# A change to a kernel

A Trainium2 kernel in raw Bass. Each change is traced through the code before it is run; then its result is given, and at the end why.

## The inputs

From the reference program:

~~~python
kernel_name = 'mk_lm_tower_d1_tok_ids2048_r4_0bc050'
~~~

The reference program's inputs, by name, type and shape:

~~~text
x: int32 [4, 512]
L0_tok_Wq: float32 [4, 512, 128]
L0_tok_Wk: float32 [4, 512, 128]
L0_attn_wq: float32 [512, 512]
L0_attn_wk: float32 [64, 512]
L0_attn_wv: float32 [64, 512]
L0_attn_wo: float32 [512, 512]
L0_attn_bq: float32 [512]
L0_attn_bk: float32 [64]
L0_attn_bv: float32 [64]
L0_ffn_ln1_w: float32 [512]
L0_ffn_ln2_w: float32 [512]
L0_ffn_wq: float32 [512, 2048]
L0_ffn_wk: float32 [512, 512]
L0_ffn_wv: float32 [512, 512]
L0_ffn_wo: float32 [2048, 512]
L0_ffn_qnorm_w: float32 [2048]
L0_ffn_knorm_w: float32 [512]
L0_ffn_router_w: float32 [512, 8]
L0_ffn_router_bias: float32 [8]
L0_ffn_wg: float32 [8, 512, 256]
L0_ffn_wu: float32 [8, 512, 256]
L0_ffn_wd: float32 [8, 256, 512]
~~~

## The kernel

This version passes the check below. Parts that the changes do not touch are left out, as marked.

~~~python
from contextlib import ExitStack
import concourse.bass as bass
import numpy as np
from concourse import mybir
F32 = mybir.dt.float32
F32R = mybir.dt.float32r
I32 = mybir.dt.int32
ALU = mybir.AluOpType
ACT = mybir.ActivationFunctionType
AX_X = mybir.AxisListType.X
P = 128
BATCH, SEQ, D = 4, 512, 512
# ... lines 13 to 20 left out
    def sb(self, name, shape, dt=F32):
        return self.ctx.enter_context(self.nc.sbuf_tensor(f"{self.stage}_{name}", shape, dt))
# ... lines 23 to 31 left out
def token_stage(nc, H, const, tok_w, ids_dram, pe_dram, iota_dram):
# ... lines 33 to 38 left out
    with ExitStack() as ctx:
# ... lines 40 to 68 left out
        w_in, w_hi, w_lo, w_now = m.sem("w_in"), m.sem("w_hi"), m.sem("w_lo"), m.sem("w_now")
# ... lines 70 to 74 left out
        waited = m.sem("waited")
# ... lines 76 to 84 left out
        def _(sp):
# ... lines 86 to 88 left out
            sp.dma_start(W[:], tok_w.rearrange("l (t p) n -> p l t n", p=P)).then_inc(w_in, 16)
        @block.gpsimd
        def _(pool):
            pool.wait_ge(w_in, 16)
            pool.tensor_copy(W_h[:].bitcast(F32R), W[:]).then_inc(w_hi, 1)
            pool.wait_ge(w_hi, 1)
            pool.tensor_tensor(W_l[:], W[:], W_h[:], ALU.subtract).then_inc(w_lo, 1)
            for t in range(TILES):
                pool.wait_ge(enc_hi, t + 1)
                pool.tensor_tensor(E_l[:, t], H[:, t], E_h[:, t].bitcast(F32), ALU.subtract).then_inc(enc_lo, 1)
            pool.wait_ge(w_lo, 1)
            with pool.Fori(0, TOK_LAYERS) as l:
# ... lines 101 to 103 left out
                for u in range(U):
# ... lines 105 to 107 left out
                    pool.tensor_tensor(E_l[:, t], H[:, t], E_h[:, t].bitcast(F32), ALU.subtract).then_inc(enc_lo, 1)
        @block.tensor
        def _(pe):
            pe.wait_ge(const_ready, 32)
            def transposes(l, b):
                pe.wait_ge(enc, l * U + QT * (b + 1))
                for t in range(DT):
                    x = b * (DT + 2) + t
                    pe.wait_ge(x_lo, l * X + older(x))
                    for j in range(QT):
                        mm = pe.transpose(X_bank[x % 2][:, bass.ts(j, P)], H[:, b * QT + j, bass.ts(t, P)], ident[:])
                    mm.then_inc(x_done, 1)
            def projections(l, b):
                if b == 0:
                    pe.wait_ge(w_now, l * 2 + 2)
                for r in range(2):
                    x = b * (DT + 2) + DT + r
                    pe.wait_ge(x_lo, l * X + b * (DT + 2) + DT)
                    for t in range(DT):
                        c = bass.ts(r, TOK_DQK)
# ... lines 128 to 130 left out
            def score(l, u):
# ... lines 132 to 135 left out
                product(pe, S_bank[u % 2][:, 0:n], (QK_h[b % 2][:, 0, bass.ts(q, P)], QK_l[b % 2][:, 0, bass.ts(q, P)]),
                        (QK_h[b % 2][:, 1, 0:n], QK_l[b % 2][:, 1, 0:n]), True, True).then_inc(s_done, 1)
            def turn(l, u):
# ... lines 139 to 141 left out
                for k in range(q + 1):
                    mm = pe.transpose(T_bank[u % 2][:, bass.ts(k, P)], Pr[u % 2][:, bass.ts(k, P)], ident[:])
                mm.then_inc(pt_done, 1)
            def apply(l, u):
# ... lines 146 to 149 left out
                for k in range(q + 1):
                    mm = product(pe, O_bank[u % 2][:], (PT_h[u % 2][:, bass.ts(k, P)], PT_l[u % 2][:, bass.ts(k, P)]),
# ... lines 152 to 168 left out
        def _(act):
            for t in range(TILES):
                act.wait_ge(enc, t + 1)
                act.copy(E_h[:, t], H[:, t]).then_inc(enc_hi, 1)
            def take(l, x):
# ... lines 174 to 176 left out
                act.copy(to, X_bank[x % 2][:]).then_inc(x_hi, 1)
# ... lines 178 to 184 left out
            def turned(l, u):
# ... lines 186 to 189 left out
                act.copy(PT_h[u % 2][:, 0:n], T_bank[u % 2][:, 0:n]).then_inc(pt_hi, 1)
            def encoded(l, u):
                b, q = unit(u)
                act.wait_ge(enc, l * U + TILES + u + 1)
                act.copy(E_h[:, b * QT + q], H[:, b * QT + q]).then_inc(enc_hi, 1)
# ... lines 195 to 211 left out
        def _(dve):
# ... lines 213 to 220 left out
            def take(l, x):
# ... lines 222 to 225 left out
                dve.tensor_tensor(lo, X_bank[x % 2][:], h.bitcast(F32), ALU.subtract).then_inc(x_lo, 1)
# ... lines 227 to 235 left out
            def turned(l, u):
# ... lines 237 to 241 left out
                dve.tensor_tensor(PT_l[u % 2][:, 0:n], T_bank[u % 2][:, 0:n], PT_h[u % 2][:, 0:n].bitcast(F32),
                                  ALU.subtract).then_inc(pt_lo, 1)
# ... lines 244 to 265 left out
def attn_project(nc, H, const, Q_jobs, K_jobs, V_jobs, w_dram, b_dram, cos_dram, sin_dram):
    HQ, HKV, DH = 16, 2, 32
    ROT = (HQ + HKV) * DH
    N = ROT + HKV * DH
    NQ = HQ * DH
    EPS = 1e-5
    ident, _, const_ready = const
    with ExitStack() as ctx:
# ... lines 274 to 294 left out
        w_in, tabs_in, w_hi, w_lo = m.sem("w_in"), m.sem("tabs_in"), m.sem("w_hi"), m.sem("w_lo")
# ... lines 296 to 298 left out
        waited = m.sem("waited")
# ... lines 300 to 303 left out
        def _(sp):
            sp.dma_start(W[:], w_dram.rearrange("(t p) n -> p t n", p=P)).then_inc(w_in, 16)
# ... lines 306 to 309 left out
        def _(pool):
            pool.wait_ge(w_in, 16)
            pool.wait_ge(w_hi, 1)
            pool.tensor_tensor(W_l[:], W[:], W_h[:].bitcast(F32), ALU.subtract).then_inc(w_lo, 1)
            pool.wait_ge(tabs_in, 48)
            def turn(b, j):
# ... lines 316 to 319 left out
                for half in range(2):
                    sn = sin[:, j, bass.ts(half, DH // 2)].unsqueeze(1).to_broadcast([P, HQ + HKV, DH // 2])
# ... lines 322 to 326 left out
        def _(pe):
            pe.wait_ge(const_ready, 32)
            def transposes(b, j):
                pe.wait_ge(ln, b * (4 * QT) + 4 * j + 4)
                pe.wait_ge(xt_lo, b * QT + older(j))
                for t in range(DT):
                    mm = pe.transpose(X_bank[j % 2][:, bass.ts(t, P)], XN[j % 2][:, bass.ts(t, P)], ident[:])
                mm.then_inc(xt_done, 1)
            def products(b, j):
                pe.wait_ge(xt_lo, b * QT + j + 1)
                pe.wait_ge(biased, b * (3 * QT) + 3 * older(j))
                for bank, lo, hi, done in ((Q_bank, 0, NQ, q_done), (KV_bank, NQ, N, kv_done)):
                    for t in range(DT):
                        mm = product(pe, bank[j % 2][:, 0:hi - lo], (XT_h[j % 2][:, bass.ts(t, P)], XT_l[j % 2][:, bass.ts(t, P)]),
                                     (W_h[:, t, lo:hi], W_l[:, t, lo:hi]), t == 0, t == DT - 1)
                    mm.then_inc(done, 1)
            pe.wait_ge(w_lo, 1)
# ... lines 344 to 350 left out
        def _(act):
            act.wait_ge(w_in, 16)
            act.copy(W_h[:], W[:]).then_inc(w_hi, 1)
            act.wait_ge(eps_ok, 1)
            with act.Fori(0, BATCH) as b:
                for j in range(QT):
# ... lines 357 to 360 left out
                    act.copy(XT_h[j % 2][:], X_bank[j % 2][:]).then_inc(xt_hi, 1)
        @block.vector
        def _(dve):
            dve.memset(eps[:], EPS).then_inc(eps_ok, 1)
            dve.wait_ge(tabs_in, 48)
            def normalise(b, j):
# ... lines 367 to 377 left out
                dve.tensor_scalar(XN[j % 2][:], H[:, t].rearrange("p o d -> p (o d)"), mv[:, 0:1], rstd[:, 0:1],
                                  ALU.subtract, ALU.mult).then_inc(ln, 1)
            def lower(b, j):
                dve.wait_ge(xt_hi, b * QT + j + 1)
                dve.tensor_tensor(XT_l[j % 2][:], X_bank[j % 2][:], XT_h[j % 2][:].bitcast(F32), ALU.subtract).then_inc(xt_lo, 1)
            def rotate(b, j):
                jobs = bass.ds(b * HKV, HKV)
                by_job = lambda x: x.rearrange("p (g c) -> p g c", g=HKV)
                cs = cos[:, j].unsqueeze(1).to_broadcast([P, HQ + HKV, DH])
# ... lines 387 to 400 left out
            with dve.Fori(0, BATCH) as b:
                for s in range(QT + 1):
                    if s < QT:
                        normalise(b, s)
                        lower(b, s)
                    if s >= 1:
                        rotate(b, s - 1)
def attn_attend(nc, H, const, Q_jobs, K_jobs, V_jobs, wo_dram):
    HQ, HKV, DH = 16, 2, 32
    R = HQ // HKV
    SIDE = P // DH
    HALVES = R // SIDE
    SCALE = DH ** -0.5
    JOBS = BATCH * HKV
    U = R * QT
# ... lines 416 to 420 left out
    EVENTS = [(QT * h - 3, "q", h % R) for h in range(1, R + 1)] + [(U - 2, "k", 0)]
# ... lines 422 to 425 left out
    with ExitStack() as ctx:
        m = Stage(nc, ctx, "at")
        Wo = m.sb("Wo", [P, HQ // SIDE, D])
        Wo_h = m.sb("Wo_h", [P, HQ // SIDE, D], F32R)
        Wo_l = m.sb("Wo_l", [P, HQ // SIDE, D], F32R)
        q_in = [m.sb(f"q_in{i}", [P, QT, P]) for i in range(2)]
# ... lines 432 to 445 left out
        w_in, w_hi, w_lo = m.sem("w_in"), m.sem("w_hi"), m.sem("w_lo")
        q_ready, k_ready, v_ready = m.sem("q_ready"), m.sem("k_ready"), m.sem("v_ready")
        op_done, op_hi, op_lo = m.sem("op_done"), m.sem("op_hi"), m.sem("op_lo")
# ... lines 449 to 451 left out
        waited = m.sem("waited")
# ... lines 453 to 459 left out
        def _(sp):
            sp.dma_start(Wo[:], wo_dram.rearrange("(g p) n -> p g n", p=P)).then_inc(w_in, 16)
        @block.gpsimd
        def _(pool):
            def bring_queries(job, h):
                src = Q_jobs[:, bass.ds(job, 1), :, bass.ts(h, DH)].rearrange("p o j c -> p (o j) c")
                pool.tensor_copy(q_in[h % 2][:].rearrange("p j (r c) -> p j r c", r=SIDE),
                                 src.unsqueeze(2).to_broadcast([P, QT, SIDE, DH])).then_inc(q_ready, 1)
            def bring_keys(job):
                src = K_jobs[:, bass.ds(job, 1)].rearrange("p o j c -> p (o j) c")
                pool.tensor_copy(k_in[:].rearrange("p j (r c) -> p j r c", r=SIDE),
                                 src.unsqueeze(2).to_broadcast([P, QT, SIDE, DH])).then_inc(k_ready, 1)
            def slot(i, s):
                for e, far, what, h in events(s):
                    before = BEFORE if what == "k" else R if h == 0 else h if h >= 3 else h - 1
                    pool.wait_ge(op_done, positive((i + far) * NE + before))
                    job = i + far + (h == 0)
                    if not isinstance(job, int):
                        job = job % JOBS
                    if what == "q":
# ... lines 480 to 487 stand in the diff
            for s in range(-LEAD, 0):
                slot(0, s)
            with pool.Fori(0, JOBS) as i:
                pool.wait_ge(pv_done, i * HALVES)
                pool.tensor_copy(V[:].unsqueeze(1), V_jobs[:, bass.ds(i, 1)]).then_inc(v_ready, 1)
                for s in range(U):
                    slot(i, s)
        @block.tensor
        def _(pe):
            pe.wait_ge(const_ready, 32)
            def transposed(src):
                for j in range(QT):
                    mm = pe.transpose(X_bank[:, bass.ts(j, P)], src[:, j], ident[:])
                mm.then_inc(op_done, 1)
            def operand(i, e, what, h):
                if what == "k":
                    pe.wait_ge(k_ready, i + 2)
                else:
                    pe.wait_ge(q_ready, i * R + (h or R) + 1)
                pe.wait_ge(op_lo, i * NE + BEFORE + e)
                transposed(k_in if what == "k" else q_in[h % 2])
            def score(i, w):
                h, q = w // QT % R, QT - 1 - w % QT
                n = width(w)
                pe.wait_ge(op_lo, (i + w // U) * NE + BEFORE + h)
                pe.wait_ge(s_masked, positive(i * U + w - 1))
                pe.matmul(S_bank[w % 2][:, 0:n], Q_s[h % 2][:, bass.ts(q, P)], K_s[:, 0:n], start=True, stop=True)\
                  .then_inc(s_done, 1)
            def turn(i, w):
                pe.wait_ge(p_norm, i * U + w + 1)
                pe.wait_ge(pt_ok, positive(i * U + w - 1))
                for k in range(width(w) // P):
                    mm = pe.transpose(T_bank[w % 2][:, bass.ts(k, P)], Pr[w % 4][:, bass.ts(k, P)], ident[:])
# ... lines 521 to 531 left out
            def out(i, g, f, j):
                pe.wait_ge(o_lo, i * HALVES + f + 1)
                pe.wait_ge(added, i * HALVES * QT + max(f * QT + j - 1, 0))
                w = bass.ds(g * HALVES + f, 1)
                product(pe, Y_bank[j % 2][:], (O_h[:, bass.ts(j, P)], O_l[:, bass.ts(j, P)]),
                        (Wo_h[:, w].rearrange("p o n -> p (o n)"), Wo_l[:, w].rearrange("p o n -> p (o n)")),
                        True, True).then_inc(wo_done, 1)
            def slot(i, g, s):
                score(i, s + LEAD)
                if s + TURN >= 0:
                    turn(i, s + TURN)
                for e, far, what, h in events(s):
                    operand(i + far, e, what, h)
                if s >= 0:
                    f, at = divmod(s, SIDE * QT)
                    for k in KEY_TILES.get(at, ()):
# ... lines 548 to 558 stand in the diff
            with pe.Fori(0, BATCH) as b:
                with pe.Fori(0, HKV) as g:
                    for s in range(U):
                        slot(b * HKV + g, g, s)
        def stacked(what, h):
            return Q_s[h % 2] if what == "q" else K_s
        @block.scalar
        def _(act):
            def upper(n, what, h):
                act.wait_ge(op_done, n)
                act.copy(stacked(what, h)[:], X_bank[:]).then_inc(op_hi, 1)
            def exps(i, w):
                n = width(w)
                act.wait_ge(s_masked, i * U + w + 1)
                act.wait_ge(rden_ok, positive(i * U + w - 3))
                act.activation(Pr[w % 4][:, 0:n], Pr[w % 4][:, 0:n], ACT.Exp, bias=least[:, w % 4:w % 4 + 1],
                               scale=-1.0, accum_out=den[:, w % 4:w % 4 + 1]).then_inc(p_done, 1)
            def turned(i, w):
                r, q = w // QT % R, QT - 1 - w % QT
                act.wait_ge(pt_done, i * U + w + 1)
                act.wait_ge(pv_done, i * HALVES + max(w // (SIDE * QT) - 1, 0))
                act.copy(PT[r // SIDE][:, r % SIDE, 0:q + 1, bass.ts(q, P)], T_bank[w % 2][:, 0:P * (q + 1)].rearrange("p (k n) -> p k n", n=P))\
                   .then_inc(pt_ok, 1)
            def slot(i, s):
                if s + TURN >= 0:
                    turned(i, s + TURN)
                for e, far, what, h in events(s):
                    if what == "k":
                        act.wait_ge(s_done, (i + far) * U + U)
                    upper((i + far) * NE + BEFORE + e + 1, what, h)
                if s >= 0 and s % (SIDE * QT) == O_HI:
                    f = s // (SIDE * QT)
                    act.wait_ge(pv_done, i * HALVES + f + 1)
# ... lines 592 to 599 stand in the diff
                slot(0, s)
            with act.Fori(0, JOBS) as i:
                for s in range(U):
                    slot(i, s)
        @block.vector
        def _(dve):
            dve.wait_ge(const_ready, 32)
            def lower(n, what, h):
                dve.wait_ge(op_hi, n)
                x = stacked(what, h)
                parts = (slice(2 * DH, 4 * DH),) if what == "q" else (slice(DH, 2 * DH), slice(3 * DH, 4 * DH))
                for rows in parts:
                    last = dve.tensor_tensor(x[rows], X_bank[rows], x[rows].bitcast(F32), ALU.subtract)
                last.then_inc(op_lo, 1)
# ... lines 614 to 625 left out
                dve.reciprocal(rden[:, one], den[:, one]).then_inc(rden_ok, 1)
                dve.wait_ge(rden_ok, i * U + w + 1)
                dve.tensor_scalar(Pr[w % 4][:, 0:n], Pr[w % 4][:, 0:n], rden[:, one], None, ALU.mult).then_inc(p_norm, 1)
            def slot(i, b, s):
                mask_scores(i, s + LEAD)
                for e, far, what, h in events(s):
                    lower((i + far) * NE + BEFORE + e + 1, what, h)
                if s >= 0 and s % (SIDE * QT) == O_LO:
                    dve.wait_ge(o_hi, i * HALVES + s // (SIDE * QT) + 1)
                    dve.tensor_tensor(O_l[:], O_bank[:], O_h[:].bitcast(F32), ALU.subtract).then_inc(o_lo, 1)
                if s + LEAD - 1 >= 0:
                    normalise(i, s + LEAD - 1)
                if s > 0 and s % (SIDE * QT) - 1 in OUT_TILES:
                    j = OUT_TILES[s % (SIDE * QT) - 1]
# ... lines 640 to 647 stand in the diff
                with dve.Fori(0, HKV) as g:
                    for s in range(U):
                        slot(b * HKV + g, b, s)
def block_project(nc, H, const, h_dram, q_dram, k_dram, v_dram, w_dram, ln1_dram, norm_dram, cos_dram, sin_dram):
    HQ, HKV, DH, RD = 16, 4, 128, 64
    NQ, NK = HQ * DH, HKV * DH
    N = NQ + 2 * NK
    ROT = NQ + NK
    CH = N // D
    LN_EPS, RMS_EPS = 1e-5, 1e-6
    ORDER = (4, 0, 1, 2, 3, 5)
    ident, _, const_ready = const
    with ExitStack() as ctx:
        m = Stage(nc, ctx, "bp")
# ... lines 662 to 672 left out
        rc = m.sb("rc", [P, HQ + HKV, RD])
        rs = m.sb("rs", [P, HQ + HKV, RD])
# ... lines 675 to 682 left out
        w_in = [m.sem(f"w_in{i}") for i in range(2)]
        w_hi, w_lo, tabs_in, saved = m.sem("w_hi"), m.sem("w_lo"), m.sem("tabs_in"), m.sem("saved")
# ... lines 685 to 690 left out
        waited = m.sem("waited")
# ... lines 692 to 696 left out
        q_view = q_dram.rearrange("(b g) (j p) n -> b j p g n", b=BATCH, p=P)
# ... lines 698 to 700 left out
        def _(sp):
            for i, c in enumerate(ORDER):
                if i >= 2:
                    sp.wait_ge(w_lo, i - 1)
                sp.dma_start(W[i % 2], w_dram[:, bass.ts(c, D)].rearrange("(t p) n -> p t n", p=P)).then_inc(w_in[i % 2], 16)
# ... lines 706 to 711 left out
            with sp.Fori(0, BATCH) as b:
                for j in range(QT):
# ... lines 714 to 716 left out
                    for view, lo, hi in ((q_view, 0, NQ), (k_view, NQ, ROT), (v_view, ROT, N)):
                        sp.dma_start(view[bass.ds(b, 1), j].rearrange("o p g n -> p (o g) n"),
                                     r[:, lo:hi].rearrange("p (g n) -> p g n", g=HKV)).then_inc(stored[j % 2], 16)
# ... lines 720 to 722 left out
        def _(pool):
            for i, c in enumerate(ORDER):
                w = bass.ts(c, D)
                pool.wait_ge(w_hi, i + 1)
                pool.tensor_tensor(W_l[:, :, w], W[i % 2], W_h[:, :, w].bitcast(F32), ALU.subtract).then_inc(w_lo, 1)
            pool.wait_ge(tabs_in, 64)
            with pool.Fori(0, BATCH) as b:
                for j in range(QT):
# ... lines 731 to 734 left out
                    for half in range(2):
                        sn = sin[:, j, bass.ts(half, RD // 2)].unsqueeze(1).to_broadcast([P, HQ + HKV, RD // 2])
                        pool.tensor_tensor(o[:, :, half], x[:, :, 1 - half], sn, ALU.mult).then_inc(turned, 1)
        @block.tensor
        def _(pe):
            pe.wait_ge(const_ready, 32)
            def transposes(b, j):
                pe.wait_ge(ln, b * (7 * QT) + 7 * j + 7)
                pe.wait_ge(xt_lo, b * QT + (j - 1 if j else 0))
                for t in range(DT):
                    mm = pe.transpose(X_bank[j % 2][:, bass.ts(t, P)], XN[:, bass.ts(t, P)], ident[:])
                mm.then_inc(xt_done, 1)
            def products(b, j, again):
                pe.wait_ge(xt_lo, b * QT + j + 1)
                for i, c in enumerate(ORDER):
                    if not again:
                        pe.wait_ge(w_lo, i + 1)
# ... lines 752 to 755 left out
                    for t in range(DT):
                        mm = product(pe, C_bank[c][:], (XT_h[j % 2][:, bass.ts(t, P)], XT_l[j % 2][:, bass.ts(t, P)]),
                                     (W_h[:, t, bass.ts(c, D)], W_l[:, t, bass.ts(c, D)]), t == 0, t == DT - 1)
# ... lines 759 to 770 left out
        def _(act):
            def halve(i):
                act.wait_ge(w_in[i % 2], 16 * (i // 2 + 1))
                act.copy(W_h[:, :, bass.ts(ORDER[i], D)], W[i % 2]).then_inc(w_hi, 1)
            act.wait_ge(eps_ok, 2)
            def norms(b, j):
# ... lines 777 to 786 left out
                act.copy(XT_h[j % 2][:], X_bank[j % 2][:]).then_inc(xt_hi, 1)
            def squares(b, j):
                for i, c in enumerate(ORDER):
                    act.wait_ge(c_done, b * (CH * QT) + CH * j + i + 1)
                    if c == 5:
# ... lines 792 to 795 left out
                        act.copy(raw[j % 2][:, ROT:N], C_bank[c][:]).then_inc(v_out, 1)
# ... lines 797 to 824 left out
        def _(dve):
# ... lines 826 to 829 left out
            def norms(b, j):
# ... lines 831 to 840 left out
                dve.tensor_scalar(x, x, mv[:, 0:1], rstd[:, 0:1], ALU.subtract, ALU.mult).then_inc(ln, 1)
# ... lines 842 to 849 left out
                dve.tensor_tensor(XT_l[j % 2][:], X_bank[j % 2][:], XT_h[j % 2][:].bitcast(F32), ALU.subtract).then_inc(xt_lo, 1)
            def leave(b, j):
                r = raw[j % 2]
                dve.wait_ge(stored[j % 2], b * (16 * 3 * QT // 2) + 16 * 3 * (j // 2))
                for i, c in enumerate(ORDER[:5]):
                    w = norm[:, bass.ts(c, D)]
                    dve.wait_ge(squared, b * (5 * QT) + 5 * j + i + 1)
                    if c == 4:
# ... lines 858 to 860 left out
                        dve.scalar_tensor_tensor(out=r[:, bass.ts(c, D)], in0=C_bank[c][:], scalar=rstd[:, 3:4], in1=w,
                                                 op0=ALU.mult, op1=ALU.mult).then_inc(left, 1)
                    else:
                        dve.tensor_tensor(r[:, bass.ts(c, D)], C_bank[c][:], w, ALU.mult).then_inc(left, 1)
                dve.wait_ge(q_std, b * QT + j)
                dve.reduce_sum(ssqs[:], ssq[:], AX_X).then_inc(q_inv, 1)
                cs = cos[:, j].unsqueeze(1).to_broadcast([P, HQ + HKV, RD])
# ... lines 868 to 881 left out
            for j in range(QT):
                if j + 1 < QT:
                    norms(BATCH - 1, j + 1)
                leave(BATCH - 1, j)
def block_attend(nc, X1, const, q_dram, k_dram, v_dram, wo_dram):
    HQ, HKV, DH = 16, 4, 128
    R = HQ // HKV
    SCALE = float(DH) ** -0.5
    JOBS = BATCH * HKV
    U = R * QT
    ident, mask, const_ready = const
    LEAD, TURN = 13, 10
    APPLY = 5
    KEY_TILES = {3: (0,), 0: (1,), 1: (2, 3)}
# ... lines 896 to 901 stand in the diff
    PRIOR = (0, 1, 3, 4, 2)
    def positive(n):
# ... lines 904 to 910 stand in the diff
        k_in = m.sb("k_in", [P, QT, P])
        v_in = m.sb("v_in", [P, QT, P])
        Q_h = [m.sb(f"Q_h{i}", [P, SEQ], F32R) for i in range(2)]
        Q_l = [m.sb(f"Q_l{i}", [P, SEQ], F32R) for i in range(2)]
        K_h, K_l = m.sb("K_h", [P, SEQ], F32R), m.sb("K_l", [P, SEQ], F32R)
        V_h, V_l = m.sb("V_h", [P, QT, P], F32R), m.sb("V_l", [P, QT, P], F32R)
        Pr = [m.sb(f"Pr{i}", [P, SEQ]) for i in range(4)]
        PT_h = [m.sb(f"PT_h{i}", [P, QT, SEQ], F32R) for i in range(2)]
        PT_l = [m.sb(f"PT_l{i}", [P, QT, SEQ], F32R) for i in range(2)]
        O_h = m.sb("O_h", [P, R, SEQ], F32R)
        O_l = m.sb("O_l", [P, R, SEQ], F32R)
        least, den, rden = m.sb("least", [P, 4]), m.sb("den", [P, 4]), m.sb("rden", [P, 4])
        S_bank = [m.bank(f"S_bank{i}") for i in range(2)]
        T_bank = [m.bank(f"T_bank{i}") for i in range(2)]
# ... lines 925 to 927 left out
        w_in = [m.sem(f"w_in{i}") for i in range(2)]
        w_hi, w_lo = m.sem("w_hi"), m.sem("w_lo")
        q_loaded = [m.sem(f"q_loaded{i}") for i in range(2)]
        k_loaded, v_loaded = m.sem("k_loaded"), m.sem("v_loaded")
        v_hi, v_lo, half_applied = m.sem("v_hi"), m.sem("v_lo"), m.sem("half_applied")
        op_done, op_hi, op_lo = m.sem("op_done"), m.sem("op_hi"), m.sem("op_lo")
        s_done, s_masked, p_done, rden_ok, p_norm = m.sem("s_done"), m.sem("s_masked"), m.sem("p_done"), m.sem("rden_ok"), m.sem("p_norm")
        pt_done, pt_hi, pt_lo, pv_done = m.sem("pt_done"), m.sem("pt_hi"), m.sem("pt_lo"), m.sem("pv_done")
        o_hi, o_lo, wo_done, added = m.sem("o_hi"), m.sem("o_lo"), m.sem("wo_done"), m.sem("added")
        waited = m.sem("waited")
        block = ctx.enter_context(nc.Block())
        def width(w):
            return P * (QT - w % QT)
        def events(s):
            far, unit = divmod(s + LEAD, U)
# ... lines 943 to 957 stand in the diff
                job = i if h else i + 1
                sp.dma_start(q_in[h % 2][:], blocked(q_dram, job % JOBS, h * P, P)).then_inc(q_loaded[h % 2], 16)
            with sp.Fori(0, JOBS) as i:
                query_load(i, 0)
                query_load(i, 1)
                sp.wait_ge(op_done, i * NE + PRIOR[4])
                sp.dma_start(k_in[:], blocked(k_dram, (i + 1) % JOBS, 0, P)).then_inc(k_loaded, 16)
                sp.wait_ge(v_lo, (i + 1) * 2)
                sp.dma_start(v_in[:], blocked(v_dram, (i + 1) % JOBS, 0, P)).then_inc(v_loaded, 16)
                query_load(i, 2)
                query_load(i, 3)
            for e in range(3):
                query_load(JOBS, e)
            for loaded, n in ((k_loaded, JOBS + 1), (v_loaded, JOBS + 1), (q_loaded[0], 2 * JOBS + 2), (q_loaded[1], 2 * JOBS + 2)):
# ... lines 972 to 986 stand in the diff
        @block.tensor
        def _(pe):
            pe.wait_ge(const_ready, 32)
            def transposed(src):
                for j in range(QT):
                    mm = pe.transpose(X_bank[:, bass.ts(j, P)], src[:, j], ident[:])
                mm.then_inc(op_done, 1)
            def operand(i, e, what, h):
                if what == "k":
                    pe.wait_ge(k_loaded, i * 16 + 32)
                else:
                    pe.wait_ge(q_loaded[h % 2], i * 32 + {1: 16, 2: 32, 3: 32, 0: 48}[h])
                pe.wait_ge(op_lo, i * NE + BEFORE + e)
                transposed(k_in if what == "k" else q_in[h % 2])
            def score(i, w):
                h, q = w // QT % R, QT - 1 - w % QT
                n = width(w)
                pe.wait_ge(op_lo, (i + w // U) * NE + BEFORE + h)
                pe.wait_ge(s_masked, positive(i * U + w - 1))
                product(pe, S_bank[w % 2][:, 0:n], (Q_h[h % 2][:, bass.ts(q, P)], Q_l[h % 2][:, bass.ts(q, P)]),
                        (K_h[:, 0:n], K_l[:, 0:n]), True, True).then_inc(s_done, 1)
            def turn(i, w):
                pe.wait_ge(p_norm, i * U + w + 1)
                pe.wait_ge(pt_lo, positive(i * U + w - 1))
                for k in range(width(w) // P):
                    mm = pe.transpose(T_bank[w % 2][:, bass.ts(k, P)], Pr[w % 4][:, bass.ts(k, P)], ident[:])
                mm.then_inc(pt_done, 1)
            def apply(i, hw, k):
                if k == 0:
                    pe.wait_ge(pt_lo, i * U + QT * (hw + 1))
                    pe.wait_ge(o_lo, i * R + hw)
                if k in (0, 2):
                    pe.wait_ge(v_lo, (i + hw // R) * 2 + k // 2 + 1)
                w = slice(k * P, SEQ)
                mm = product(pe, O_bank[:, w], (V_h[:, k], V_l[:, k]), (PT_h[hw % 2][:, k, w], PT_l[hw % 2][:, k, w]),
                             k == 0, k == QT - 1)
                if k == 1:
                    mm.then_inc(half_applied, 1)
# ... lines 1025 to 1030 stand in the diff
                    w = bass.ds(g * R + h, 1)
                    mm = product(pe, Y_bank[j % 2][:], (O_h[:, h, bass.ts(j, P)], O_l[:, h, bass.ts(j, P)]),
                                 (Wo_h[:, w].rearrange("p o n -> p (o n)"), Wo_l[:, w].rearrange("p o n -> p (o n)")),
                                 h == 0, h == R - 1)
                mm.then_inc(wo_done, 1)
            def slot(i, g, s):
                score(i, s + LEAD)
                if s + TURN >= 0:
                    turn(i, s + TURN)
                for e, far, what, h in events(s):
                    operand(i + far, e, what, h)
                if s + APPLY >= 0:
                    for k in KEY_TILES.get(s % QT, ()):
# ... lines 1044 to 1057 stand in the diff
                        slot(b * HKV + g, g, s)
            for key_tile in range(1, QT):
                apply(JOBS - 1, (U - 1 + APPLY) // QT, key_tile)
        def halves(what, h):
            return (Q_h[h % 2][:], Q_l[h % 2][:]) if what == "q" else (K_h[:], K_l[:])
        @block.scalar
        def _(act):
            def upper(n, what, h):
                act.wait_ge(op_done, n)
                act.copy(halves(what, h)[0], X_bank[:]).then_inc(op_hi, 1)
            def values(i, half):
                w = bass.ts(half, QT // 2)
                act.wait_ge(v_loaded, i * 16 + 16)
                act.wait_ge(pv_done if half else half_applied, i * R)
                act.copy(V_h[:, w], v_in[:, w]).then_inc(v_hi, 1)
# ... lines 1073 to 1078 left out
            def turned(i, w):
                hw, q = w // QT, QT - 1 - w % QT
                act.wait_ge(pt_done, i * U + w + 1)
                act.wait_ge(pv_done, positive(i * R + hw - 1))
                act.copy(PT_h[hw % 2][:, 0:q + 1, bass.ts(q, P)], T_bank[w % 2][:, 0:P * (q + 1)].rearrange("p (k n) -> p k n", n=P))\
                   .then_inc(pt_hi, 1)
            def slot(i, s):
                if s + TURN >= 0:
                    turned(i, s + TURN)
                for e, far, what, h in events(s):
                    if what == "k":
                        act.wait_ge(s_done, (i + far) * U + U)
                    upper((i + far) * NE + BEFORE + e + 1, what, h)
                if s in VALUES:
                    values(i + 1, VALUES[s])
                if s + SPLIT >= 0 and (s + SPLIT) % QT == 0:
                    hw = (s + SPLIT) // QT
                    act.wait_ge(pv_done, i * R + hw + 1)
# ... lines 1097 to 1111 stand in the diff
        @block.vector
        def _(dve):
            def lower(n, what, h):
                hi, lo = halves(what, h)
                dve.wait_ge(op_hi, n)
                dve.tensor_tensor(lo, X_bank[:], hi.bitcast(F32), ALU.subtract).then_inc(op_lo, 1)
            def mask_scores(i, w):
                n = width(w)
                dve.wait_ge(s_done, i * U + w + 1)
                dve.wait_ge(pt_done, positive(i * U + w - 3))
                dve.sem_inc(waited, 1)
                dve.tensor_tensor_reduce(out=Pr[w % 4][:, 0:n], in0=S_bank[w % 2][:, 0:n], in1=mask[:, SEQ - n:SEQ],
                                         scale=-SCALE, scalar=-MASKED, op0=ALU.add, op1=ALU.min,
                                         accum_out=least[:, w % 4:w % 4 + 1]).then_inc(s_masked, 1)
            def normalise(i, w):
# ... lines 1127 to 1132 left out
            def turned(i, w):
                hw, q = w // QT, QT - 1 - w % QT
                dve.wait_ge(pt_hi, i * U + w + 1)
                to = (slice(None), slice(0, q + 1), bass.ts(q, P))
                dve.tensor_tensor(PT_l[hw % 2][to], T_bank[w % 2][:, 0:P * (q + 1)].rearrange("p (k n) -> p k n", n=P),
                                  PT_h[hw % 2][to].bitcast(F32), ALU.subtract).then_inc(pt_lo, 1)
            def slot(i, b, s):
                mask_scores(i, s + LEAD)
                if s + TURN >= 0:
                    turned(i, s + TURN)
                for e, far, what, h in events(s):
                    lower((i + far) * NE + BEFORE + e + 1, what, h)
                if s + LEAD - 1 >= 0:
                    normalise(i, s + LEAD - 1)
                if s + SPLIT >= 0 and (s + SPLIT) % QT == 0:
                    hw = (s + SPLIT) // QT
                    dve.wait_ge(o_hi, i * R + hw + 1)
                    dve.tensor_tensor(O_l[:, hw % R], O_bank[:], O_h[:, hw % R].bitcast(F32), ALU.subtract).then_inc(o_lo, 1)
                if s - 1 in OUT_TILES:
                    j = OUT_TILES[s - 1]
                    x = X1[:, bass.ds(b * QT + j, 1)].rearrange("p o d -> p (o d)")
# ... lines 1154 to 1161 stand in the diff
                with dve.Fori(0, HKV) as g:
                    for s in range(U):
                        slot(b * HKV + g, b, s)
def route(nc, H, const, h_dram, T_h, T_l, comb, ln2_dram, router_dram, rbias_dram, before_dram):
    E = 8
    TOPK = 2
    RMS_EPS = 1e-6
    ident, _, const_ready = const
    with ExitStack() as ctx:
        m = Stage(nc, ctx, "ro")
        ln2 = m.sb("ln2", [P, D])
        Wr = m.sb("Wr", [P, DT, E])
        rbias = m.sb("rbias", [P, E])
        before = m.sb("before", [P, E, E])
# ... lines 1176 to 1190 left out
        waited = m.sem("waited")
# ... lines 1192 to 1209 left out
        def _(pe):
            pe.wait_ge(const_ready, 32)
            pe.wait_ge(tabs_in, 64)
            with pe.Fori(0, BATCH) as b:
                for s in range(QT + 1):
                    if s < QT:
# ... lines 1216 to 1218 left out
                        for t in range(DT):
                            mm = pe.transpose(X_bank[j % 2][:, bass.ts(t, P)], XN[j % 2][:, bass.ts(t, P)], ident[:])
                        mm.then_inc(xt_done, 1)
                    if s >= 1:
# ... lines 1223 to 1227 left out
                        for t in range(DT):
                            mm = pe.matmul(L_bank[:, bass.ts(j, E)], XT[j % 2][:, bass.ts(t, P)], Wr[:, t], start=t == 0, stop=t == DT - 1)
                        mm.then_inc(l_done, 1)
        @block.scalar
        def _(act):
            act.wait_ge(eps_ok, 1)
            with act.Fori(0, BATCH) as b:
                for j in range(QT):
# ... lines 1236 to 1243 left out
                    act.copy(T_h[:, :, bass.ds(n * P, P)], X_bank[j % 2][:].rearrange("p (t n) -> p t n", n=P)).then_inc(xt_hi, 1)
# ... lines 1245 to 1248 left out
        def _(dve):
# ... lines 1250 to 1265 left out
            def lower(b, j):
                n = b * QT + j
                w = bass.ds(n * P, P)
                x = X_bank[j % 2][:].rearrange("p (t n) -> p t n", n=P)
                dve.wait_ge(xt_hi, n + 1)
                dve.tensor_tensor(T_l[:, :, w], x, T_h[:, :, w].bitcast(F32), ALU.subtract).then_inc(xt_lo, 1)
                dve.wait_ge(l_done, b * QT + older(j))
                dve.tensor_copy(XT[j % 2][:], X_bank[j % 2][:]).then_inc(xt_lo, 1)
# ... lines 1274 to 1303 left out
            with dve.Fori(0, BATCH) as b:
                for s in range(QT + 1):
                    if s < QT:
                        normalise(b, s)
                    if s >= 1:
                        lower(b, s - 1)
                select(b)
def experts(nc, H, T_h, T_l, comb, out, wg_dram, wu_dram, wd_dram):
    E, I = 8, 256
# ... lines 1313 to 1317 left out
    with ExitStack() as ctx:
# ... lines 1319 to 1332 left out
        w_in, wd_in = [m.sem(f"w_in{i}") for i in range(2)], m.sem("wd_in")
        w_hi, w_lo = m.sem("w_hi"), m.sem("w_lo")
        g_done, u_done, gated, acted, a_hi, a_lo = (m.sem(x) for x in ("g_done", "u_done", "gated", "acted", "a_hi", "a_lo"))
        y_done, added, stored = m.sem("y_done"), m.sem("added"), m.sem("stored")
        waited = m.sem("waited")
# ... lines 1338 to 1343 left out
        def _(sp):
            with sp.Fori(0, E + 1) as e:
                sp.wait_ge(w_lo, e * 2)
                for i, w in enumerate((wg_dram, wu_dram)):
                    sp.dma_start(Win[:, :, bass.ts(i, I)], w[bass.ds(e % E, 1)].rearrange("o (t p) i -> p (o t) i", p=P)).then_inc(w_in[i], 16)
                sp.dma_start(Wdin[:], wd_dram[bass.ds(e % E, 1)].rearrange("o (t p) n -> p (o t) n", p=P)).then_inc(wd_in, 16)
            for in_sem in (*w_in, wd_in):
                sp.wait_ge(in_sem, 16 * (E + 1))
            for c in range(CHUNKS):
                sp.wait_ge(added, (E - 1) * TILES + CT * (c + 1))
                sp.dma_start(out[bass.ts(c, 512)].rearrange("(t p) d -> p t d", p=P), H[:, bass.ts(c, CT)]).then_inc(stored, 16)
            sp.wait_ge(stored, 16 * CHUNKS)
        @block.gpsimd
        def _(pool):
            def halve(e, x):
                pool.wait_ge(w_hi, e * 2 + 1)
                pool.tensor_tensor(W_l[x][:], Win[:], W_h[x][:].bitcast(F32), ALU.subtract).then_inc(w_lo, 1)
                pool.wait_ge(w_hi, e * 2 + 2)
                pool.tensor_tensor(Wd_l[x][:], Wdin[:], Wd_h[x][:].bitcast(F32), ALU.subtract).then_inc(w_lo, 1)
            def lower(u, n):
                for i in range(IT):
                    pool.wait_ge(a_hi, n * IT + i + 1)
                    pool.tensor_tensor(A_l[u % 2][:, i], act_[i][:], A_h[u % 2][:, i].bitcast(F32), ALU.subtract).then_inc(a_lo, 1)
            halve(0, 0)
            with pool.Fori(0, E // PAIR) as k:
                for u in range(U):
                    lower(u, k * U + u)
# ... lines 1371 to 1373 left out
        def _(act):
            def halve(k, x):
                e, y = k * PAIR + x, x % PAIR
                act.wait_ge(w_in[0], e * 16 + 16)
                act.wait_ge(w_in[1], e * 16 + 16)
                act.copy(W_h[y][:], Win[:]).then_inc(w_hi, 1)
                act.wait_ge(wd_in, e * 16 + 16)
                act.copy(Wd_h[y][:], Wdin[:]).then_inc(w_hi, 1)
            halve(0, 0)
            with act.Fori(0, E // PAIR) as k:
                for u in range(U):
# ... lines 1385 to 1389 left out
                    for i in range(IT):
                        act.wait_ge(acted, k * (U * IT) + u * IT + i + 1)
                        act.copy(A_h[u % 2][:, i], act_[i][:]).then_inc(a_hi, 1)
# ... lines 1393 to 1415 left out
        def _(pe):
            def gate_up(k, u):
                x, c = u // CHUNKS, u % CHUNKS
                w = bass.ts(c, 512)
                if c == 0:
                    pe.wait_ge(w_lo, k * (2 * PAIR) + 2 * x + 2)
# ... lines 1422 to 1429 left out
            def down(k, u):
                x = u // CHUNKS
                pe.wait_ge(a_lo, k * (U * IT) + u * IT + IT)
                for j in range(CT):
                    pe.wait_ge(added, k * NY + max(u * CT + j + 1 - CT, 0))
                    for i in range(IT):
                        mm = product(pe, Y_bank[j][:], (A_h[u % 2][:, i, bass.ts(j, P)], A_l[u % 2][:, i, bass.ts(j, P)]),
# ... lines 1437 to 1444 left out
def bass_lm_tower(nc, ids, tok_w, attn_w, attn_b, attn_wo, ln1, ln2, blk_w, blk_norm, blk_wo, router, rbias, wg, wu, wd,
                  pos, iota, ident_d, mask_d, cos32, sin32, cos64, sin64, before, out):
    h_dram = nc.dram_tensor("h_saved", [P, TILES, D], F32, kind="Internal").ap()
    q_dram = nc.dram_tensor("q_rows", [16, SEQ, 512], F32, kind="Internal").ap()
    k_dram = nc.dram_tensor("k_rows", [16, SEQ, 128], F32, kind="Internal").ap()
    v_dram = nc.dram_tensor("v_rows", [16, SEQ, 128], F32, kind="Internal").ap()
    with ExitStack() as ctx:
# ... lines 1452 to 1467 left out
        block_project(nc, H, const, h_dram, q_dram, k_dram, v_dram, blk_w, ln1, blk_norm, cos64, sin64)
        block_attend(nc, H, const, q_dram, k_dram, v_dram, blk_wo)
# ... lines 1470 to 1525 left out
~~~

## The check

Each version is built for the chip and then run in the instruction-level simulator with its race detector on. The run must end, and the outputs must be finite and agree with the reference within bounds. A version can fail by a data race, a semaphore race, a deadlock, NaN or inf, wrong values, a read of memory that it has not written, or a refusal by the build. The simulator fills memory that was never written with NaN and refuses most reads of bytes that still belong to an earlier tile.

## Change 1, to the kernel above

~~~diff
--- before.py
+++ after.py
@@ -480,8 +480,8 @@
                         bring_queries(job, h)
                     else:
                         bring_keys(job)
+            bring_queries(0, 0)
             bring_keys(0)
-            bring_queries(0, 0)
             pool.wait_ge(w_in, 16)
             pool.wait_ge(w_hi, 1)
             pool.tensor_tensor(Wo_l[:], Wo[:], Wo_h[:].bitcast(F32), ALU.subtract).then_inc(w_lo, 1)
@@ -548,11 +548,11 @@
                         apply(i, f, k)
                     if at in OUT_TILES:
                         out(i, g, f, OUT_TILES[at])
+            pe.wait_ge(q_ready, 1)
+            transposed(q_in[0])
             pe.wait_ge(k_ready, 1)
+            pe.wait_ge(op_lo, 1)
             transposed(k_in)
-            pe.wait_ge(q_ready, 1)
-            pe.wait_ge(op_lo, 1)
-            transposed(q_in[0])
             for s in range(-LEAD, 0):
                 slot(0, 0, s)
             pe.wait_ge(w_lo, 1)
@@ -592,8 +592,8 @@
                     act.wait_ge(wo_done, (i * HALVES + f) * QT)
                     act.copy(O_h[:], O_bank[:]).then_inc(o_hi, 1)
                 exps(i, s + LEAD)
-            upper(1, "k", 0)
-            upper(2, "q", 0)
+            upper(1, "q", 0)
+            upper(2, "k", 0)
             act.wait_ge(w_in, 16)
             act.copy(Wo_h[:], Wo[:]).then_inc(w_hi, 1)
             for s in range(-LEAD, 0):
@@ -640,8 +640,8 @@
                     x = H[:, bass.ds(b * QT + j, 1)].rearrange("p o d -> p (o d)")
                     dve.wait_ge(wo_done, (i * HALVES + s // (SIDE * QT)) * QT + j + 1)
                     dve.tensor_tensor(x, Y_bank[j % 2][:], x, ALU.add).then_inc(added, 1)
-            lower(1, "k", 0)
-            lower(2, "q", 0)
+            lower(1, "q", 0)
+            lower(2, "k", 0)
             for s in range(-LEAD, 0):
                 slot(0, 0, s)
             with dve.Fori(0, BATCH) as b:
@@ -896,6 +896,7 @@
     SPLIT = 2
     VALUES = {9: 0, 10: 1}
     OUT_TILES = {11: 0, 12: 1, 13: 2, 14: 3}
+    WEIGHTS, RELOADS = {-12: 0, -11: 1, -5: 2, -2: 3}, {-8: 2, -7: 3}
     EVENTS = [(1, "q", 1), (5, "q", 2), (9, "q", 3), (13, "q", 0), (14, "k", 0)]
     NE = len(EVENTS)
     BEFORE = 2
@@ -904,7 +905,7 @@
         return max(n, 0) if isinstance(n, int) else n
     with ExitStack() as ctx:
         m = Stage(nc, ctx, "ba")
-        Wo = [m.sb(f"Wo{i}", [P, D]) for i in range(2)]
+        Wo = [m.sb(f"Wo{i}", [P, R, D]) for i in range(2)]
         Wo_h = m.sb("Wo_h", [P, HQ, D], F32R)
         Wo_l = m.sb("Wo_l", [P, HQ, D], F32R)
         q_in = [m.sb(f"q_in{i}", [P, QT, P]) for i in range(2)]
@@ -943,15 +944,14 @@
             return [(e, far, what, h) for e, (at, what, h) in enumerate(EVENTS) if at == unit]
         def blocked(dram, job, lo, n):
             return dram[bass.ds(job, 1), :, lo:lo + n].rearrange("o (j p) n -> p (o j) n", p=P)
+        wo_view = wo_dram.rearrange("(g h p) n -> g p h n", g=HKV, p=P)
         @block.sync
         def _(sp):
+            sp.dma_start(q_in[0][:], blocked(q_dram, 0, 0, P)).then_inc(q_loaded[0], 16)
             sp.dma_start(k_in[:], blocked(k_dram, 0, 0, P)).then_inc(k_loaded, 16)
-            sp.dma_start(q_in[0][:], blocked(q_dram, 0, 0, P)).then_inc(q_loaded[0], 16)
             sp.dma_start(v_in[:], blocked(v_dram, 0, 0, P)).then_inc(v_loaded, 16)
-            for h in range(HQ):
-                if h >= 2:
-                    sp.wait_ge(w_lo, h - 1)
-                sp.dma_start(Wo[h % 2][:], wo_dram[bass.ts(h, P)]).then_inc(w_in[h % 2], 16)
+            for g in range(2):
+                sp.dma_start(Wo[g][:], wo_view[g]).then_inc(w_in[g], 16)
             def query_load(i, e):
                 h = EVENTS[e][2]
                 sp.wait_ge(op_done, i * NE + PRIOR[e])
@@ -972,15 +972,16 @@
                 sp.wait_ge(loaded, 16 * n)
         @block.gpsimd
         def _(pool):
-            for h in range(HQ):
-                pool.wait_ge(w_hi, h + 1)
-                pool.tensor_tensor(Wo_l[:, h], Wo[h % 2][:], Wo_h[:, h].bitcast(F32), ALU.subtract).then_inc(w_lo, 1)
             def values(i, half):
                 w = bass.ts(half, QT // 2)
                 pool.wait_ge(v_hi, i * 2 + half + 1)
                 pool.tensor_tensor(V_l[:, w], v_in[:, w], V_h[:, w].bitcast(F32), ALU.subtract).then_inc(v_lo, 1)
             for half in range(2):
                 values(0, half)
+            for g in range(HKV):
+                w = bass.ts(g, R)
+                pool.wait_ge(w_hi, g + 1)
+                pool.tensor_tensor(Wo_l[:, w], Wo[g % 2][:], Wo_h[:, w].bitcast(F32), ALU.subtract).then_inc(w_lo, 1)
             with pool.Fori(0, JOBS) as i:
                 for half in range(2):
                     values(i + 1, half)
@@ -1025,6 +1026,7 @@
                 if k == QT - 1:
                     mm.then_inc(pv_done, 1)
             def out(i, g, j):
+                pe.wait_ge(w_lo, HKV)
                 pe.wait_ge(o_lo, i * R + R)
                 pe.wait_ge(added, i * QT + max(j - 1, 0))
                 for h in range(R):
@@ -1044,14 +1046,13 @@
                         apply(i, (s + APPLY) // QT, k)
                 if s in OUT_TILES:
                     out(i, g, OUT_TILES[s])
+            pe.wait_ge(q_loaded[0], 16)
+            transposed(q_in[0])
             pe.wait_ge(k_loaded, 16)
+            pe.wait_ge(op_lo, 1)
             transposed(k_in)
-            pe.wait_ge(q_loaded[0], 16)
-            pe.wait_ge(op_lo, 1)
-            transposed(q_in[0])
             for s in range(-LEAD, 0):
                 slot(0, 0, s)
-            pe.wait_ge(w_lo, HQ)
             with pe.Fori(0, BATCH) as b:
                 with pe.Fori(0, HKV) as g:
                     for s in range(U):
@@ -1097,15 +1098,20 @@
                     act.wait_ge(wo_done, (i + hw // R) * QT)
                     act.copy(O_h[:, hw % R], O_bank[:]).then_inc(o_hi, 1)
                 exps(i, s + LEAD)
-            upper(1, "k", 0)
-            upper(2, "q", 0)
+            upper(1, "q", 0)
+            upper(2, "k", 0)
             for half in range(2):
                 values(0, half)
-            for h in range(HQ):
-                act.wait_ge(w_in[h % 2], 16 * (h // 2 + 1))
-                act.copy(Wo_h[:, h], Wo[h % 2][:]).then_inc(w_hi, 1)
             for s in range(-LEAD, 0):
                 slot(0, s)
+                if s in RELOADS:
+                    g = RELOADS[s]
+                    act.wait_ge(w_lo, g - 1)
+                    act.dma_start(Wo[g % 2][:], wo_view[g]).then_inc(w_in[g % 2], 16)
+                if s in WEIGHTS:
+                    g = WEIGHTS[s]
+                    act.wait_ge(w_in[g % 2], 16 * (g // 2 + 1))
+                    act.copy(Wo_h[:, bass.ts(g, R)], Wo[g % 2][:]).then_inc(w_hi, 1)
             with act.Fori(0, JOBS) as i:
                 for s in range(U):
                     slot(i, s)
@@ -1154,8 +1160,8 @@
                     dve.wait_ge(wo_done, i * QT + j + 1)
                     dve.tensor_tensor(x, Y_bank[j % 2][:], x, ALU.add).then_inc(added, 1)
             dve.wait_ge(const_ready, 32)
-            lower(1, "k", 0)
-            lower(2, "q", 0)
+            lower(1, "q", 0)
+            lower(2, "k", 0)
             for s in range(-LEAD, 0):
                 slot(0, 0, s)
             with dve.Fori(0, BATCH) as b:
~~~

### Trace

1. Hunks, in order.
- attn_attend, gpsimd: `bring_queries(0, 0)` now precedes `bring_keys(0)` (q_in[0], k_in, q_ready, k_ready).
- attn_attend, tensor: q_in[0] becomes op 1 and k_in op 2 (X_bank, op_done).
- attn_attend, scalar and vector: `upper` and `lower` take "q" with 1 and "k" with 2 (Q_s[0], K_s, op_hi, op_lo).
- block_attend constants: WEIGHTS and RELOADS are new.
- Wo grows from two [P, D] to two [P, R, D].
- sync: q load before k load; sixteen weight loads become two group loads through wo_view; the `w_lo, h - 1` waits go.
- gpsimd: values(0, ·) first, then four group subtractions (Wo_l, w_lo).
- tensor: `out` waits w_lo 4; the old wait for HQ goes; ops 1 and 2 swap.
- scalar: ops swap; copies to Wo_h and two reload DMAs move into the slots s < 0.
- vector: ops swap.

2. attn_attend, handshake on X_bank. PE waits q_ready 1, transposes q_in[0], op_done 1. ACT `upper(1, "q", 0)` copies X_bank to Q_s[0], op_hi 1. DVE `lower(1, "q", 0)` waits op_hi 1, op_lo 1. PE waits k_ready 1 and `op_lo, 1`, then overwrites X_bank with the keys. Both readers of op 1 are behind op_lo 1, so no bank conflict. Score w=0 waits op_lo at BEFORE + h. BEFORE of this stage is in left-out lines; two initial ops and `upper(... + BEFORE + e + 1)` make it 2, so both operands are there whichever came first.

3. attn_attend, refill of staging. Does a later pool copy count on keys being op 1? For "k" the wait is op_done at BEFORE, 2 for job 0, which now is exactly the key transpose. For h=2 it is op_done 1, now exactly the query transpose that read q_in[0]. Under the old order that wait alone would have named the key; `pool.wait_ge(w_hi, 1)` covered it, since ACT raises w_hi after `upper(2, ...)`. That wait remains. In later jobs h=0 is op i*NE+1 and the key i*NE+2 (R=8, NE=9), so the new start matches the steady numbering.

4. block_attend, space. Wo goes from 4 KiB to 16 KiB per partition. The sum: Wo 16, Wo_h and Wo_l 64, q_in/k_in/v_in 8, Q and K halves 12, V halves 4, Pr 8, PT halves 32, O halves 16: 160 KiB. H is [P, 16, 512] fp32, 32 KiB; mask and ident about 2.5 KiB. That is near 195 KiB plus under 100 bytes of scalars. The Trainium skill's SBUF page gives about 208 KiB usable. Could T_h and T_l (64 KiB) also be live here? With the old 4 KiB Wo the total would already have exceeded the limit, so no. Lines 1452 to 1467 are left out, and a small extra buffer there cannot be counted; the margin is about 13 KiB.

5. Weight view and operands. wo_dram rows are HQ*DH = 2048; "(g h p) n" with g=4, p=128 gives h=4. wo_view[g] is [128, 4, 512], row (g*4+h)*128+p, landing in Wo_h[:, g*4+h]. `out` reads `g * R + h`, the same head. Each DMA has 128 partitions and contiguous 2 KiB runs, so few descriptors. Issue from ACT is HWDGE, which the DMA page allows. The ACT copy and Pool subtraction touch SBUF only, with equal [P, 4, 512] shapes.

6. Sync queue after the removed w_lo waits. What did those protect? The old loop held query_load back until w_lo 14. Now `query_load(0, 0)` writes q_in[1] at once, its first write. `query_load(0, 1)` writes q_in[0] after op_done 1 (PRIOR[1]=1). Op 1 is now `transposed(q_in[0])`, so the read is over. The key reload waits op_done 2, now the key. The v_in reload waits v_lo 2: Pool has read both halves, and ACT's reads precede through v_hi. query_load(0, 2) waits op 3 (h=1 in q_in[1]); query_load(0, 3) waits op 4 (h=2 in q_in[0]). A middle job i=5: h=2 waits op_done 26, and h=0 of job 5 was op 4*5+2+3+1 = 26. For the tail, i=16, h=1 waits 80, and h=3 of job 15 is 75+5 = 80. This closes.

7. Can two DMAs in flight share a semaphore? q_loaded[0]: PE waits 16 before op 1, and the next DMA waits op_done 1. q_loaded[1]: the second waits op 3, which follows PE's wait for 16. k_loaded: the second waits op 2, after PE's wait for 16. v_loaded: the second waits v_lo 2, after ACT's wait for 16. w_in[0]: ACT waits 16 at s=-12 and issues g=2 at s=-8; w_in[1]: waits 16 at s=-11 and issues g=3 at s=-7. SP's and ACT's increments therefore never mix below a threshold.

8. Reload of Wo. At s=-8, g=2: `act.wait_ge(w_lo, g - 1)` is w_lo 1. Pool raises it after reading Wo[0] and Wo_h group 0, itself behind w_hi 1, ACT's copy completion. So both readers of Wo[0] are finished before the DMA. At s=-7, w_lo 2 covers Wo[1] likewise. At s=-5 ACT waits w_in[0] 32, copies group 2, w_hi 3; at s=-2 w_in[1] 32, group 3, w_hi 4. Pool's g=2 read waits w_hi 3, hence after the landing. These two reloads need a semaphore wait on the earlier users, not queue order, and each has one.

9. Cycle check. Before the slots, ACT does values(0, 0) and values(0, 1), with thresholds of zero on half_applied and pv_done. Pool starts on v_hi 1 and 2, so v_lo 2 follows, then w_hi 1 from s=-12. ACT at s=-8 needs w_lo 1 only; at s=-7, w_lo 2, from w_hi 2 raised at s=-11. Pool's groups 2 and 3 need s=-5 and s=-2. Nothing PE does before s=11 waits w_lo, so ACT's s_masked and pt_done waits in slots -13 to -1 progress. PE's apply from s=-5 waits pt_lo and v_lo, not w_lo. Pool enters its Fori after w_hi 4; v_hi 3 comes at s=9. No cycle.

10. Does something rely on PE's removed `w_lo, HQ` wait? PE reads Wo_h and Wo_l only in `out`, which starts with `pe.wait_ge(w_lo, HKV)`; w_lo ends at 4 and is not raised later in the printed Pool code, so the wait holds on every trip. w_lo 4 orders Wo_l directly and Wo_h through w_hi 4.

11. X_bank and Q/K halves in block_attend. PE op 2 waits op_lo 1, which DVE raises after op_hi 1; q1 (e=0) waits op_lo 2. Score waits op_lo 2 for h=0. `lower(1, "q", 0)` uses Q_h[0] and Q_l[0], `lower(2, "k", 0)` K_h and K_l, matching `upper`. The four programs agree in order.

12. Weighing: no fault was found. The riskiest new access is ACT's reload DMA into Wo[0] and Wo[1], closed by `act.wait_ge(w_lo, g - 1)`; the early q_in[0] refill is closed by op 1 now being the query. The remaining doubt is unseen allocations against the 12 KiB growth. The forecast is that the version passes.

Verdict before the run: it passes the check (chance of passing: 88 in 100).

### Result

The version passed the check.

## Why change 1 passed

A near version failed with a data race:

~~~text
RaceCondition: Single-core race (core 0)
WRITE(ba_q_in0) without proper synchronization with prior op WRITE(ba_q_in0) that updates ba_q_loaded0 to 16, but this WRITE only waited on ba_q_loaded0 >= 0. Both are SDMA packets (numbered per (queue, engine) ring, over the whole run, in the order their producers registered them): prior is packets on HWDGE queue of SP (qSPDynamicHW) engines 0,1,2,3,4,5,6,7,8,9,10,11,12,13,14,15 (#71 on engine 0); current is packets on HWDGE queue of SP (qSPDynamicHW) engines 0,1,2,3,4,5,6,7,8,9,10,11,12,13,14,15 (#76 on engine 0): same ring (engine 0), but no packet from #71 up to (not including) #76 carries [cut]
[cut]
~~~

From that version to this one (the hunks that bear on the fault; 5 others are left out):

~~~diff
--- before.py
+++ after.py
@@ -1047,9 +1047,9 @@
                 if s in OUT_TILES:
                     out(i, g, OUT_TILES[s])
+            pe.wait_ge(q_loaded[0], 16)
+            transposed(q_in[0])
             pe.wait_ge(k_loaded, 16)
+            pe.wait_ge(op_lo, 1)
             transposed(k_in)
-            pe.wait_ge(q_loaded[0], 16)
-            pe.wait_ge(op_lo, 1)
-            transposed(q_in[0])
             for s in range(-LEAD, 0):
                 slot(0, 0, s)
@@ -1099,6 +1099,6 @@
                     act.copy(O_h[:, hw % R], O_bank[:]).then_inc(o_hi, 1)
                 exps(i, s + LEAD)
-            upper(1, "k", 0)
-            upper(2, "q", 0)
+            upper(1, "q", 0)
+            upper(2, "k", 0)
             for half in range(2):
                 values(0, half)
@@ -1161,6 +1161,6 @@
                     dve.tensor_tensor(x, Y_bank[j % 2][:], x, ALU.add).then_inc(added, 1)
             dve.wait_ge(const_ready, 32)
-            lower(1, "k", 0)
-            lower(2, "q", 0)
+            lower(1, "q", 0)
+            lower(2, "k", 0)
             for s in range(-LEAD, 0):
                 slot(0, 0, s)
~~~

The risky place is the second write of `q_in[0]` in `block_attend`. `query_load(0, 1)` brings h=2 into it after `sp.wait_ge(op_done, i * NE + PRIOR[e])`, a threshold of 1. It is sound only if operand 1 is the transpose of `q_in[0]`. Here PE runs `pe.wait_ge(q_loaded[0], 16)`, then `transposed(q_in[0])`, so op_done 1 means that the first load has landed and been read.

In the near version operand 1 was `transposed(k_in)`, behind `k_loaded` only. Op_done 1 then proved nothing about `q_in[0]`. The message names that pair: a WRITE of `ba_q_in0` after an earlier one that takes `ba_q_loaded0` to 16, having waited only for >= 0. Both sit on SP's queue, and the DMA skill page says that two DMAs on one queue are not ordered; a completion wait is needed.

The passing kernel had the key-first order too. There `sp.wait_ge(w_lo, h - 1)`, up to 14, held SP back: w_lo needs w_hi, which ACT raised only after `upper(2, "q", 0)`, hence after op_done 2. Both later versions drop that wait; the swap replaces it. The rule comes from the code's counts, the skill page and the message.

On a chip. No chip run of this version is shown, and a pass in the simulator leaves that open.

The trace in hindsight. The forecast was right. Step 6 decided it: it asked what the removed w_lo waits protected and closed the refill with operand 1 being `transposed(q_in[0])`; step 7 added the shared-semaphore side. Recounted: old last wait 14, job 5 threshold 26, tail 80, listed buffers 160 KiB, Wo growth 12 KiB. Step 2 inferred BEFORE as 2 for `attn_attend` from left-out lines, and step 4 could not see every allocation. The pass settles that the build finds space and that the simulator sees no race or deadlock here.

To carry over. When a change removes waits from a DMA queue, recheck each later refill's threshold against the operand number that really reads that buffer; a count of finished operands does not protect a buffer that a later operand has still to read.
